# A change to a kernel

A Trainium2 kernel in raw Bass. Each change is traced through the code before it is run; then its result is given, and at the end why.

## The inputs

From the reference program:

~~~python
kernel_name = 'mk_flamingo_gated_d2_seqx_r8_11a623'
~~~

The reference program's inputs, by name, type and shape:

~~~text
x: float32 [16, 128, 128]
ctx_1024: float32 [16, 128, 128]
g_xattn: float32 [2]
g_ffn: float32 [2]
L0_xattn_Wq: float32 [128, 128]
L0_xattn_bq: float32 [128]
L0_xattn_Wk: float32 [128, 128]
L0_xattn_bk: float32 [128]
L0_xattn_Wv: float32 [128, 128]
L0_xattn_bv: float32 [128]
L0_xattn_Wo: float32 [128, 128]
L0_xattn_bo: float32 [128]
L0_ffn_router_w: float32 [128, 8]
L0_ffn_router_b: float32 [8]
L0_ffn_w1: float32 [8, 128, 1024]
L0_ffn_w2: float32 [8, 512, 128]
L1_xattn_w_q: float32 [128, 128]
L1_xattn_w_k: float32 [128, 128]
L1_xattn_w_v: float32 [128, 128]
L1_xattn_w_o: float32 [128, 128]
L1_ffn_W1: float32 [8, 128, 512]
L1_ffn_b1: float32 [8, 512]
L1_ffn_W2: float32 [8, 512, 128]
L1_ffn_b2: float32 [8, 128]
~~~

## The kernel

This version passes the check below. Parts that the changes do not touch are left out, as marked.

~~~python
import numpy as np
import concourse.bass as bass
from concourse import mybir
from contextlib import ExitStack
class Chain:
    def __init__(self, eng, sem):
        self.eng, self.sem, self.k = eng, sem, 0
    def link(self, ins):
        ins.then_inc(self.sem, 1)
        self.k += 1
        self.eng.wait_ge(self.sem, self.k)
def wait(eng, sem, count):
    if count > 0:
        eng.wait_ge(sem, count)
FFN = (512, 512)
def build(nc, A, out):
# ... lines 17 to 19 left out
    NB, T, D = A["x"].shape
    H, HD = 16, 8
    NE = A["rw"].shape[1]
# ... lines 23 to 25 left out
    G, GB = 4, NB // 4
    GT = GB * T
    NTOK = NB * T
    KD = NTOK // T - 1
    K = NE + KD
    KP = K + 1
    TT = NTOK // T
    NI = 2 * TT + NE - 1
    NJ = NI + 1
    BLOCK = 8
    R = 4
    RW = 2 * R
    XR, AHEAD, FIRST = 8, 6, 4
    EPS = 1e-5
# ... lines 40 to 45 stand in the diff
    ROWS = 4
    ONES = 1.0019378662109375
# ... lines 48 to 54 stand in the diff
    def sem(name):
        return ctx.enter_context(nc.semaphore(name))
    def bc(ap, at, n):
        shape = list(ap.shape)
        return ap.unsqueeze(at).broadcast_to(shape[:at] + [n] + shape[at:])
    def scratch(name, shape, dt=f32):
        return nc.dram_tensor(name, shape, dt, kind="Internal").ap()
    with ctx:
# ... lines 63 to 65 left out
        rows_d = {k: scratch(f"rows_{k}_d", (NTOK, 2 * D)) for k in "bd"}
        back_d = scratch("back_d", (NTOK + K * T, D))
        b2pair_d = scratch("b2pair_d", (NE, D))
        bank = [ctx.enter_context(nc.psum_tensor(f"bank{i}", [128, 512], f32)) for i in range(4)]
        pairA = ctx.enter_context(nc.psum_tensor("pairA", [128, 2, 512], f32))
        pairB = ctx.enter_context(nc.psum_tensor("pairB", [128, 2, 512], f32))
# ... lines 72 to 76 left out
        before = sb("before", [128, 128], bf16)
# ... lines 78 to 80 left out
        iota_e = sb("iota_e", [128, NE])
        iota_tile = sb("iota_tile", [1, KD])
        first_of = sb("first_of", [128, NE])
        iota_p = sb("iota_p", [128, T])
        iota_pb = sb("iota_pb", [128, T], bf16)
        place_b = sb("place_b", [128, NB], bf16)
        part = sb("part", [128, 1])
        spare = sb("spare", [128, KP])
# ... lines 89 to 94 stand in the diff
        wq0, wk0, wv0, wo0 = (sb(n, [128, 128]) for n in ("wq0", "wk0", "wv0", "wo0"))
        wq1, wk1, wv1, wo1 = (sb(n, [128, 128]) for n in ("wq1", "wk1", "wv1", "wo1"))
        bqk = sb("bqk", [1, 2, 128])
        bo_row = sb("bo_row", [1, 128])
        bv_col = sb("bv_col", [128, 1])
        rw = sb("rw", [128, NE])
        rb = sb("rb", [128, NE])
        len_row = sb("len_row", [1, 128])
        b2a = sb("b2a", [NE, D])
        b2b = sb("b2b", [NE, D])
        x = sb("x", [128, NB, D])
        xn = sb("xn", [128, NB, D])
        ctx_s = sb("ctx_s", [128, NB, D])
        big = sb("big", [128, NB, 128])
        ctxT = sb("ctxT", [128, NTOK])
        vals = sb("vals", [128, NB, D])
# ... lines 111 to 125 left out
        an = sb("an", [128, D])
# ... lines 127 to 144 left out
        logit = sb("logit", [128, NB, NE])
        lw = sb("lw", [128, 3, NB, NE])
        oh = sb("oh", [128, NB, NE])
        ohb = sb("ohb", [128, NB + 1, NE], bf16)
        r16 = sb("r16", [128, 8, NB])
# ... lines 150 to 156 left out
        ohk = sb("ohk", [128, NB, 3, KP], bf16)
# ... lines 158 to 161 left out
        inv = sb("inv", [128, 4, KP])
        inv_i = sb("inv_i", [128, 2, KP], i32)
# ... lines 164 to 181 left out
        S = {}
        def s(name):
            if name not in S:
                S[name] = sem("s_" + name)
            return S[name]
        PE, DV, AC, SP, PO = [], [], [], [], []
        ch = {}
        def chain(eng, name):
            if name not in ch:
                ch[name] = Chain(eng, s("chain_" + name))
            return ch[name]
# ... lines 193 to 196 left out
        def rstd(eng, c, nth, lo=0, hi=NB):
            me, mo, ve, vo = (st[:, lo:hi, k] for k in (1, 4, 2, 5))
            diff, total, var, y, t, u, mean, nmr = (lnv[:, k, lo:hi] for k in range(8))
            eng.tensor_tensor(diff, me, mo, ALU.subtract)
            eng.tensor_tensor(total, me, mo, ALU.add)
            c.link(eng.tensor_tensor(var, ve, vo, ALU.add))
            eng.tensor_scalar(mean, total, 0.5, None, ALU.mult)
            c.link(eng.tensor_tensor(t, diff, diff, ALU.mult))
            c.link(eng.scalar_tensor_tensor(u, t, D / 4.0, var, ALU.mult, ALU.add))
            c.link(eng.tensor_scalar(var, u, VSCALE / D, VSCALE * EPS, ALU.mult, ALU.add))
            c.link(eng.tensor_scalar(lni[:, lo:hi], var.bitcast(i32), 1, None, ALU.logical_shift_right))
            c.link(eng.tensor_scalar(y.bitcast(i32), lni[:, lo:hi], -1.0, float(GUESS - 2 ** 31), ALU.mult, ALU.add))
            c.link(eng.tensor_tensor(t, y, y, ALU.mult))
            c.link(eng.tensor_tensor(u, t, var, ALU.mult))
            c.link(eng.scalar_tensor_tensor(y, u, -K2, y, ALU.add, ALU.mult))
            c.link(eng.tensor_tensor(t, y, y, ALU.mult))
            c.link(eng.tensor_tensor(u, t, var, ALU.mult))
            c.link(eng.scalar_tensor_tensor(t, u, -10.0 / (3.0 * K1 ** 2), u, ALU.add, ALU.mult))
            c.link(eng.scalar_tensor_tensor(y, t, 5.0 / K1 ** 4, y, ALU.add, ALU.mult))
            eng.scalar_tensor_tensor(nmr, mean, -1.0, y, ALU.mult, ALU.mult).then_inc(s("rstd"), 1)
            eng.wait_ge(s("rstd"), nth)
        def spread(eng, c, lo, hi):
            me, mo, ve, vo = (st[:, lo:hi, k] for k in (1, 4, 2, 5))
            less, diff, total, var, u, mean = (lnv[:, k, lo:hi] for k in (0, 1, 2, 4, 5, 6))
            eng.tensor_tensor(diff, me, mo, ALU.subtract)
            eng.tensor_tensor(total, me, mo, ALU.add)
            c.link(eng.scalar_tensor_tensor(var, ve, D * EPS, vo, ALU.add, ALU.add))
            eng.tensor_scalar(mean, total, 0.5, None, ALU.mult)
            eng.tensor_scalar(less, total, -0.5, None, ALU.mult)
            c.link(eng.scalar_tensor_tensor(u, diff, 0.25, diff, ALU.mult, ALU.mult))
            eng.scalar_tensor_tensor(var, var, 1.0 / D, u, ALU.mult, ALU.add).then_inc(s("spread"), 1)
        def root(eng, nth, lo, hi):
            eng.wait_ge(s("spread"), nth)
# ... lines 230 to 236 stand in the diff
            return eng.activation(xn[:, b, :], x[:, b, :], ACT.Identity, bias=NMR[:, b:b + 1], scale=RSTD[:, b:b + 1])
        xn_made = {name: 0 for name in "DAP"}
        def normalise(nth, who, own=True):
            before_ = dict(xn_made)
            for queue, name, one in ((DV, "D", norm_dve), (AC, "A", norm_act), (PO, "P", norm_dve)):
                mine = [j for j in range(GB) if who[j] == name]
                if not mine:
                    continue
                xn_made[name] += G
                def run(eng, mine=mine, name=name, one=one):
                    eng.wait_ge(s("rstd"), nth)
                    for g in range(G):
                        for j in mine:
                            i = one(eng, g * GB + j)
                        i.then_inc(s(f"xn{name}"), 1)
                if own or name != "D":
                    queue.append(run)
            def ready(eng, g):
                for name in sorted(set(who)):
                    eng.wait_ge(s(f"xn{name}"), before_[name] + g + 1)
            return ready
        def warm(eng, bank_, n):
            for _ in range(n):
                eng.matmul(bank_, onesb[:, :], fill_b[:, :], start=True, stop=True)
        def load_x(eng, g):
            eng.dma_start(x[:, g * GB:(g + 1) * GB, :], A["x"][g * GB:(g + 1) * GB].rearrange("b t d -> t b d")).then_inc(s(f"x_in{g}"), 16)
        def loads_sp(eng):
            for g in range(G // 2):
                load_x(eng, g)
            for n, t in (("wv0", wv0), ("wo0", wo0), ("wq0", wq0), ("wk0", wk0)):
                eng.dma_start(t[:, :], A[n]).then_inc(s("w0"), 16)
            eng.dma_start(bqk[:, 0, :], A["bq"]).then_inc(s("w0"), 16)
            eng.dma_start(bqk[:, 1, :], A["bk"]).then_inc(s("w0"), 16)
            eng.dma_start(bo_row[:, :], A["bo"]).then_inc(s("w0"), 16)
            eng.dma_start(bv_col[:, :], A["bv"]).then_inc(s("w0"), 16)
            for n, t in (("wk1", wk1), ("wv1", wv1), ("wq1", wq1), ("wo1", wo1)):
                eng.dma_start(t[:, :], A[n]).then_inc(s("w1"), 16)
            eng.dma_start(rw[:, :], A["rw"]).then_inc(s("w1"), 16)
            eng.dma_start(rb[:, :], A["rb"].broadcast_to((128, NE))).then_inc(s("w1"), 16)
            eng.dma_start(b2a[:, :], A["b2"]).then_inc(s("w1"), 16)
            eng.dma_start(b2b[0:NE - 1, :], A["b2"][1:NE, :]).then_inc(s("w1"), 16)
            eng.dma_start(b2b[NE - 1:NE, :], A["b2"][0:1, :]).then_inc(s("w1"), 16)
# ... lines 279 to 284 left out
        first_weights(A["wts0"], range(3))
        def loads_act(eng):
            for g in range(G // 2, G):
                load_x(eng, g)
            eng.dma_start(gates[:, :], A["gates"].broadcast_to((128, 4))).then_inc(s("gates"), 16)
            for g in range(G):
                eng.dma_start(ctx_s[:, g * GB:(g + 1) * GB, :], A["ctx"][g * GB:(g + 1) * GB].rearrange("b t d -> t b d")).then_inc(s(f"ctx{g}"), 16)
            eng.wait_ge(s("gates"), 16)
            eng.activation(tg[:, :], gates[:, :], ACT.Tanh).then_inc(s("tg"), 1)
        AC.append(loads_act)
        def consts(eng):
# ... lines 296 to 299 left out
            eng.affine_select(out=ident[:, :], in_=ident[:, :], compare_op=ALU.not_equal, fill=1.0,
                              base=0, pattern=[[-1, 128]], channel_multiplier=1).then_inc(s("first_consts"), 1)
# ... lines 302 to 305 left out
            eng.memset(len_row[:, :], float(T))
            eng.wait_ge(s("c0"), 2)
            eng.affine_select(out=onehot_b[:, :, :], in_=onehot_b[:, :, :], compare_op=ALU.not_equal, fill=1.0,
                              base=0, pattern=[[1, NB], [-1, NB]], channel_multiplier=0).then_inc(s("first_consts"), 1)
            eng.memset(before[:, :], 1.0)
            eng.iota(iota_e[:, :], pattern=[[1, NE]], base=0, channel_multiplier=0, allow_small_or_imprecise_dtypes=True)
            eng.iota(iota_tile[:, :], pattern=[[1, KD]], base=0, channel_multiplier=0, allow_small_or_imprecise_dtypes=True)
            eng.iota(first_of[:, :], pattern=[[-T, NE]], base=T * (NE - 1), channel_multiplier=0, allow_small_or_imprecise_dtypes=True)
            eng.iota(iota_p[:, :], pattern=[[1, T]], base=0, channel_multiplier=0, allow_small_or_imprecise_dtypes=True)
            eng.iota(iota_pb[:, :], pattern=[[1, T]], base=0, channel_multiplier=0, allow_small_or_imprecise_dtypes=True)
            eng.iota(part[:, :], pattern=[[0, 1]], base=0, channel_multiplier=1, allow_small_or_imprecise_dtypes=True)
            eng.iota(spare[:, :], pattern=[[T, KP]], base=NTOK, channel_multiplier=1, allow_small_or_imprecise_dtypes=True)
# ... lines 318 to 323 stand in the diff
            eng.wait_ge(s("c0"), 3)
            eng.affine_select(out=two_of[:, 1:2], in_=two_of[:, 1:2], compare_op=ALU.not_equal, fill=1000.0,
                              base=1 - TT, pattern=[[0, 1]], channel_multiplier=1)
            eng.affine_select(out=before[:, :], in_=before[:, :], compare_op=ALU.is_gt, fill=0.0,
                              base=0, pattern=[[1, 128]], channel_multiplier=-1)
# ... lines 329 to 344 left out
        PO.append(consts)
        def a_stats(eng):
            c = chain(eng, "dve")
            for b in range(NB):
                if b % GB == 0:
                    eng.wait_ge(s(f"x_in{b // GB}"), 16)
                i = stats(eng, slice(b, b + 1))
            c.link(i)
            rstd(eng, c, RSTD_A)
        DV.append(a_stats)
        def a_weights(eng):
            eng.wait_ge(s("first_consts"), 3)
            eng.tensor_tensor(ohr[:, :, :], onehot_b[:, :, :], bc(RSTD, 2, NB), ALU.mult).then_inc(s("ohr"), 1)
        DV.append(a_weights)
        def a_csum(eng):
            for g in range(G):
                eng.wait_ge(s("ctxT"), g + 1)
# ... lines 362 to 365 left out
        def a_pe(eng):
# ... lines 367 to 369 left out
            for g in range(G):
                eng.wait_ge(s(f"ctx{g}"), 16)
                if g >= 2:
                    eng.wait_ge(s("ctxT"), g - 1)
# ... lines 374 to 393 left out
            eng.wait_ge(s("ctxT"), G)
# ... lines 395 to 401 left out
        def a_act(eng):
            for g in range(G):
                eng.wait_ge(s("ctxTp"), g + 1)
                eng.activation(ctxT[:, g * GT:(g + 1) * GT], bank[g % 2], ACT.Copy).then_inc(s("ctxT"), 1)
            eng.wait_ge(s("a_products"), XSUM)
            eng.activation(sums[:, :], bank[4][0:NB, 0:D], ACT.Copy).then_inc(s("sums"), 1)
# ... lines 408 to 411 left out
            eng.activation(bvo[:, :], bank[3][:, 128:256], ACT.Copy, scale=tg[:, 0:1]).then_inc(s("wvo"), 1)
            eng.wait_ge(s("a_products"), SUMST)
            eng.activation(sumsT[:, 0, :], bank[5][:, 0:NB], ACT.Copy).then_inc(s("sumsT"), 1)
            eng.activation(wo1[:, :], wo1[:, :], ACT.Copy, scale=tg[:, 1:2])
            for g in range(G):
# ... lines 417 to 420 left out
                eng.activation(parts[:, g, 0, :], bank[g], ACT.Copy).then_inc(s("k1"), 1)
# ... lines 422 to 437 left out
        def a_pool(eng):
            eng.wait_ge(s("wvo"), 1)
            eng.wait_ge(s("a_products"), XSUM)
            eng.tensor_tensor(x[:, :, :], x[:, :, :], bc(bvo[:, :], 1, NB), ALU.add).then_inc(s("xb"), 1)
        PO.append(a_pool)
        def a_sp(eng):
# ... lines 444 to 447 left out
            for g in range(G):
                eng.dma_start(big[:, g * GB:(g + 1) * GB, :], src[:, g * GB:(g + 1) * GB, :]).then_inc(s(f"ctx{g}"), 16)
        SP.append(a_sp)
        first_weights(A["wts0"], range(3, NE))
        def k_act(eng):
            for g in range(G):
                eng.wait_ge(s("kr1"), g + 1)
                eng.activation(parts[:, g, 1, :], res[:, g % 2, :], ACT.Copy).then_inc(s("k2"), 1)
        AC.append(k_act)
        def k_dve(eng):
            def rest(g):
                eng.wait_ge(s("k2"), g + 1)
                eng.tensor_tensor(parts[:, g, 2, :], res[:, g % 2, :], parts[:, g, 1, :], ALU.subtract).then_inc(s("kp"), 1)
            for g in range(G):
# ... lines 462 to 465 left out
                eng.tensor_tensor(res[:, g % 2, :], bank[g], parts[:, g, 0, :], ALU.subtract).then_inc(s("kr1"), 1)
            rest(G - 2)
            rest(G - 1)
        DV.append(k_dve)
        def k_sp(eng):
            for g in range(G):
# ... lines 472 to 477 left out
        def ctxmix_pe(eng):
            def mixed(g):
# ... lines 480 to 482 left out
                for j in range(GB):
                    i = eng.matmul(bank[6 + g % 2][:, j * D:(j + 1) * D], gt[:, g % 2, j * T:(j + 1) * T], wvo[:, :], start=True, stop=True)
                i.then_inc(s("mix"), 1)
            for g in range(G):
# ... lines 487 to 489 left out
                for j in range(GB):
                    b = g * GB + j
                    i = eng.matmul(bank[4 + g % 2][:, j * T:(j + 1) * T], ctx_s[:, b, :], big[:, b, :], start=True, stop=True)
# ... lines 493 to 495 left out
            mixed(G - 1)
        PE.append(ctxmix_pe)
        def ctxmix_act(eng):
            for g in range(G):
                eng.wait_ge(s("gtp"), g + 1)
                if g >= 2:
# ... lines 502 to 507 stand in the diff
                eng.wait_ge(s("mix"), g + 1)
                v = x[:, g * GB:(g + 1) * GB, :].rearrange("p b d -> p (b d)")
                eng.tensor_tensor(v, bank[6 + g % 2], v, ALU.add).then_inc(s("x1"), 1)
# ... lines 511 to 517 stand in the diff
                for deco, steps in ((block.tensor, PE), (block.vector, DV), (block.scalar, AC), (block.sync, SP), (block.gpsimd, PO)):
                    def body(eng, steps=steps):
                        for f in steps:
                            f(eng)
                    deco(body)
        def nearest(eng, c, dst, src):
            c.link(eng.tensor_scalar(dst, src, ROUND, -ROUND, ALU.add, ALU.add))
# ... lines 525 to 548 stand in the diff
        def x1_out(eng):
            for g in range(G):
                eng.wait_ge(s("x1"), g + 1)
                row_out(eng, "b", g, 1, x)
        SP.append(x1_out)
        def rank_pe(nth):
            def pe(eng):
                eng.wait_ge(s("oh"), nth)
                eng.matmul(bank[3][:, 0:(NB + 1) * NE], before[:, :], ohb[:, :, :].rearrange("p b e -> p (b e)"), start=True, stop=False)
                for b in range(NB):
                    i = eng.matmul(bank[3][:, (b + 1) * NE:(NB + 1) * NE].rearrange("p (b e) -> p b e", e=NE), onesb[:, :],
                                   bc(ohb[:, b, :], 1, NB - b), start=False, stop=(b == NB - 1))
                if nth == 2:
                    eng.wait_ge(s("less"), 1)
                    eng.matmul(bank[2][:, 0:NE], onesb[:, :], less_s[:, 1:1 + NE], start=True, stop=True)
                    i = eng.matmul(bank[3][:, 0:NB * NE].rearrange("p (b e) -> p b e", e=NE), onesb[:, :],
                                   bc(less_s[:, 0:NE], 1, NB), start=False, stop=True, skip_group_check=True)
                i.then_inc(s("rank"), 1)
            PE.append(pe)
        def xn_out(tag, xn_ready):
            def sp(eng):
                for g in range(G):
                    xn_ready(eng, g)
                    row_out(eng, tag, g, 0, xn)
# ... lines 573 to 579 stand in the diff
                floor_div(eng, c, cnt[:, 0, :], cnt[:, 1, :], bank[3][:, NB * NE:(NB + 1) * NE], T, T - 1)
                c.link(eng.tensor_scalar(pre[:, 0, 4:4 + NE], cnt[:, 0, :], -1.0, 0.0, ALU.add, ALU.max))
                for n, d in enumerate((1, 2, 4)):
                    c.link(eng.tensor_tensor(pre[:, n + 1, 4:4 + NE], pre[:, n, 4:4 + NE], pre[:, n, 4 - d:4 + NE - d], ALU.add))
# ... lines 584 to 609 stand in the diff
                eng.tensor_copy(te_i[:, 1, :], te_r[:, 2, :]).then_inc(s("te"), 1)
                c.link(eng.tensor_scalar(inv[:, 1, :], inv[:, 0, :], -1.0, 1.0, ALU.mult, ALU.add))
                c.link(eng.tensor_tensor(inv[:, 2, :], inv[:, 1, :], spare[:, :], ALU.mult))
                eng.tensor_tensor(inv_i[:, 1, :], inv[:, 3, :], inv[:, 2, :], ALU.add).then_inc(s("scatter"), 1)
            DV.append(dve)
            def act(eng):
                eng.wait_ge(s("tile"), 1)
                eng.activation(ohk[:, :, 1, :], ohk[:, :, 0, :], ACT.Copy, scale=part[:, 0:1]).then_inc(s("hotk"), 1)
            AC.append(act)
            def pe2(eng):
                eng.wait_ge(s("hotk"), 1)
                eng.wait_ge(s("hotb"), 1)
                for b in range(NB):
                    if b % (NB // 2) == 0:
                        eng.wait_ge(s("hot"), 1 + b // (NB // 2))
                    i = eng.matmul(bank[4][:, 0:3 * KP], ohp[:, b, :], ohk[:, b, :, :].rearrange("p a k -> p (a k)"),
                                   start=(b == 0), stop=(b == NB - 1))
                i.then_inc(s("inv"), 1)
                warm(eng, bank[5], WARM[3])
            PE.append(pe2)
            xn_out("b", xn_ready)
        def route_d(xn_ready):
# ... lines 632 to 634 left out
            base, crossed, first, back = of_tile[:, 0:2], of_tile[:, 2:4], of_tile[:, 4:5], of_tile[:, 5:6]
            expert, wrap, away, low, gate = (job[:, k, :] for k in range(5))
            at_tile, at_back, segTp, of_job = bank[3][0:1, 0:NJ], bank[3][0:1, 64:64 + NJ], bank[3][0:TT, 128:128 + T], bank[3][:, 256:256 + NJ]
            def dve(eng):
                c = chain(eng, "dve")
                eng.wait_ge(s("rank"), 2)
                rank = bank[3][:, 0:NB * NE].rearrange("p (b e) -> p b e", e=NE)
                c.link(eng.tensor_tensor(lw[:, 2, :, :], rank, oh[:, :, :], ALU.mult))
                slot, q, tile = (r16[:, k, :] for k in (0, 6, 7))
                c.link(eng.reduce_sum(slot, lw[:, 2, :, :], AX))
                floor_div(eng, c, tile, q, slot, T)
                eng.tensor_tensor(ohk[:, :, 0, 0:KT], bc(iota_p[:, 0:KT], 1, NB), bc(tile, 2, KT), ALU.is_equal).then_inc(s("tile"), 1)
                eng.scalar_tensor_tensor(place_b[:, :], tile, -float(T), slot, ALU.mult, ALU.add).then_inc(s("tile"), 1)
                eng.wait_ge(s("tile"), 3)
                eng.tensor_tensor(ohk[:, :, 2, 0:KT], ohk[:, :, 0, 0:KT], bc(iota_pb[:, 0:NB], 2, KT), ALU.mult).then_inc(s("hotb"), 1)
                eng.wait_ge(s("tile"), 4)
                for half in (slice(0, NB // 2), slice(NB // 2, NB)):
                    eng.tensor_tensor(ohp[:, half, :], bc(iota_pb[:, :], 1, NB // 2), bc(place_b[:, half], 2, T), ALU.is_equal).then_inc(s("hot"), 1)
# ... lines 653 to 658 left out
                eng.wait_ge(s("inv"), 2)
                c.link(eng.tensor_copy(inv[:, 0:2, 0:KT], bank[4][:, 0:2 * KT].rearrange("p (a k) -> p a k", a=2)))
                eng.scalar_tensor_tensor(inv_i[:, 0, 0:KT], inv[:, 1, 0:KT], float(T), inv[:, 0, 0:KT], ALU.mult, ALU.add).then_inc(s("gather"), 1)
# ... lines 662 to 668 left out
                eng.tensor_tensor(begun[:, 2, :], begun[:, 0, :], begun[:, 1, :], ALU.subtract).then_inc(s("job_made"), 1)
# ... lines 670 to 679 left out
                eng.tensor_scalar(segT[:, :], segTp, back, None, ALU.subtract).then_inc(s("job_made"), 1)
# ... lines 681 to 686 left out
            def act(eng):
                eng.wait_ge(s("tile"), 3)
                eng.activation(ohk[:, :, 1, 0:KT], ohk[:, :, 0, 0:KT], ACT.Copy, scale=part[:, 0:1]).then_inc(s("hotk"), 1)
            AC.append(act)
            def pe2(eng):
                eng.wait_ge(s("hotk"), 2)
                eng.wait_ge(s("hotb"), 2)
                for b in range(NB):
                    if b % (NB // 2) == 0:
                        eng.wait_ge(s("hot"), 3 + b // (NB // 2))
                    i = eng.matmul(bank[4][:, 0:2 * KT].rearrange("p (a k) -> p a k", a=2), ohp[:, b, :], ohk[:, b, 1:3, 0:KT],
                                   start=(b == 0), stop=(b == NB - 1))
                i.then_inc(s("inv"), 1)
                warm(eng, bank[5], WARM[7])
# ... lines 701 to 703 left out
                warm(eng, bank[5], WARM[8])
# ... lines 705 to 708 left out
                warm(eng, bank[5], WARM[9])
            PE.append(pe2)
# ... lines 711 to 714 left out
                self.k, self.r, self.turn = k, k % R, k // R
                self.x, self.first, self.last, self.bank = k % XR, k == 0, k == K - 1, k % 2
            def plus(self, d):
                return Tile(self.k + d)
        def tiles(step):
            def run(eng):
# ... lines 721 to 734 stand in the diff
                if g >= 2:
                    eng.wait_ge(s("xbT"), g - 1)
                for j in range(GB):
                    i = eng.transpose(bank[g % 2][:, j * T:(j + 1) * T], xn[:, g * GB + j, :], ident[:, :])
                i.then_inc(s("xbTp"), 1)
                if g >= 1:
                    logits(g - 1)
# ... lines 742 to 768 stand in the diff
            eng.tensor_scalar(maxp[:, :], r16[:, 5, :], tg[:, 2:3], None, ALU.mult).then_inc(s("maxp"), 1)
        DV.append(b_dve)
        route_b(ready_b)
        SP.append(k_sp)
        def experts_b(wts, meanwhile):
# ... lines 774 to 781 left out
            def fetch(eng, slot, e):
                eng.dma_start(wring[:, slot, 0:W0], wts[e].rearrange("a p w -> (a p) w")).then_inc(w_in[slot], 16)
            def weights(eng, t):
# ... lines 785 to 788 left out
                slot, use = ring(t)
                e = eng.value_load(te_i[0:1, 0, t.k - NE:t.k - NE + 1], min_val=0, max_val=NE - 1)
                wait(eng, n["yp"], t.k - RW + 1)
                fetch(eng, slot, ds(e, 1))
            SP.append(tiles(weights))
            SP.append(meanwhile)
            def turn_over(eng, t):
                wait(eng, n["xT"], t.k)
                wait(eng, *row_in(t))
                eng.transpose(bank[0][:, 0:T], xt[:, t.x, 0:D], ident[:, :]).then_inc(n["xTp"], 1)
            def up(eng, t):
                slot, use = ring(t)
                wait(eng, n["xT"], t.k + 1)
                wait(eng, n["act"], t.k - 1)
                wait(eng, w_in[slot], (use + 1) * 16)
                P = (pairA, pairB)[t.bank]
# ... lines 805 to 809 left out
            def down(eng, t):
                slot, use = ring(t)
# ... lines 812 to 874 left out
            def gather(eng, t):
                wait(eng, n["y"], t.k - XR + 1)
                eng.indirect_dma_start(out=xt[:, t.x, :], out_offset=None, in_=rows_d["b"],
                                       in_offset=bass.IndirectOffsetOnAxis(ap=inv_i[:, 0, t.k:t.k + 1], axis=0)).then_inc(xt_in[t.x], 16)
# ... lines 879 to 892 left out
            def pool(eng):
                eng.wait_ge(s("gather"), 1)
                eng.wait_ge(s("rows_b"), 16 * 2 * G)
# ... lines 896 to 906 left out
            def sp_back(eng):
# ... lines 908 to 910 left out
                for g in range(G):
                    eng.dma_start(x[:, g * GB:(g + 1) * GB, :], v[:, g * GB:(g + 1) * GB, :]).then_inc(s(f"x_in{g}"), 16)
            SP.append(sp_back)
        def experts_d(wts, gate):
# ... lines 915 to 927 left out
            def job_block(engine, row, k):
                _, values = nc.values_load_multi_w_load_instructions(
# ... lines 930 to 943 left out
            def turn_over(eng, t):
                wait(eng, n["xT"], t - 1)
                wait(eng, *row_in(t))
                eng.transpose(bank[0][:, t % 2 * T:(t % 2 + 1) * T], xs[:, t, 0:D], ident[:, :]).then_inc(n["xTp"], 1)
            def up(eng, i, tau):
# ... lines 949 to 952 left out
                P = (pairA, pairB)[i % 2]
# ... lines 954 to 1003 left out
            def add_job(eng, i, tau):
# ... lines 1005 to 1008 left out
                eng.scalar_tensor_tensor(kept, bank[1 + i % 2][:, 0:D], gate[:, i:i + 1], kept, ALU.mult, ALU.add).then_inc(n["y"], 1)
            def add_b2(eng, t):
                wait(eng, n["y"], last_job(t) - 1)
                wait(eng, b2_in[t % R], 16 * (t // R + 1))
                eng.tensor_tensor(xs[:, t, D:2 * D], xs[:, t, D:2 * D], b2r[:, t % R, :], ALU.add).then_inc(s("xb2"), 1)
# ... lines 1014 to 1030 left out
            def gather(eng, t):
                eng.indirect_dma_start(out=xs[:, t, :], out_offset=None, in_=rows_d["d"],
                                       in_offset=bass.IndirectOffsetOnAxis(ap=inv_i[:, 0, t:t + 1], axis=0)).then_inc(xt_in[t % XR], 16)
# ... lines 1034 to 1036 left out
            def scatter(eng, t):
                wait(eng, n["y"], last_job(t) + 1)
                wait(eng, s("xb2"), t + 1)
                eng.indirect_dma_start(out=out.rearrange("b t d -> (b t) d"), out_offset=bass.IndirectOffsetOnAxis(ap=inv_i[:, 0, t:t + 1], axis=0),
                                       in_=xs[:, t, D:2 * D], in_offset=None).then_inc(s("y_out_d"), 16)
            def pool(eng):
                eng.wait_ge(s("gather"), 2)
                eng.wait_ge(s("rows_d"), 16 * 2 * G)
# ... lines 1045 to 1063 left out
        def load_ones(eng, slot):
            eng.dma_start(kslot[slot][SK:SM, :, :], kslot[0][SK:SM, :, :]).then_inc(s("ones"), 16)
# ... lines 1066 to 1076 left out
        def early_keys(eng):
            eng.wait_ge(s("kparts_d"), 16 * 4 * G)
# ... lines 1079 to 1090 left out
        def ready_c(eng, k):
            eng.wait_ge(s("xnA"), xn_before["A"] + (1, 2, 4, 8, 12)[k])
            if k < 3:
                eng.wait_ge(s("xnD"), xn_before["D"] + (1, 2, 4)[k])
# ... lines 1095 to 1100 left out
        def q_transposes(eng, k):
# ... lines 1102 to 1108 left out
            for j in range(n):
                i = eng.transpose(t_bank(k)[:, j * T:(j + 1) * T], xn[:, b + j, :], ident[:, :])
            i.then_inc(s("xcTp"), 1)
        def q_product(eng, k):
# ... lines 1113 to 1116 left out
            eng.matmul(p_bank(k)[:, 0:n * T], wq1[:, :], big[:, b:b + n, :].rearrange("p b t -> p (b t)"), start=True, stop=True)\
               .then_inc(s("qproj"), 1)
        def q_copy(eng, k):
            b, n = CHUNKS[k]
            eng.wait_ge(s("xcTp"), k + 1)
            eng.activation(big[:, b:b + n, :].rearrange("p b t -> p (b t)"), t_bank(k)[:, 0:n * T], ACT.Copy).then_inc(s("xcT"), 1)
        def q_first(eng, k):
            g, mine, w = cols(k)
            eng.wait_ge(s("qproj"), k + 1)
            eng.activation(parts[:, g, 0, mine], p_bank(k)[:, 0:w], ACT.Copy, scale=QS).then_inc(s("q1"), 1)
        def q_rest(eng, k):
# ... lines 1128 to 1131 left out
            eng.scalar_tensor_tensor(res[:, k % 2, 0:w], p_bank(k)[:, 0:w], QS, parts[:, g, 0, mine], ALU.mult, ALU.subtract)\
               .then_inc(s("qr1"), 1)
        def q_second_pool(eng, k):
            g, mine, w = cols(k)
            eng.wait_ge(s("qr1"), k + 1)
            eng.tensor_copy(parts[:, g, 1, mine], res[:, k % 2, 0:w]).then_inc(s("q2"), 1)
        def q_third(eng, k):
# ... lines 1139 to 1146 stand in the diff
            warm(eng, bank[7], WARM[10])
            q_transposes(eng, 2)
            warm(eng, bank[7], WARM[11])
            q_product(eng, 2)
            warm(eng, bank[7], WARM[5])
        PE.append(q_pe)
        def normal(eng, *batches):
            for b in batches:
                norm_act(eng, b).then_inc(s("xnA"), 1)
        def q_act(eng):
            eng.activation(gt[:, 0, 0:1], zeros[:, 0:1], ACT.Exp)
            eng.wait_ge(s("rstd"), RSTD_C0)
            normal(eng, 1, 3)
            for k in range(FIRST_CHUNKS):
                q_copy(eng, k)
                q_first(eng, k)
            eng.wait_ge(s("rstd"), RSTD_C1)
            normal(eng, 6, 7)
            q_copy(eng, 2)
            q_first(eng, 2)
# ... lines 1167 to 1177 stand in the diff
            def take(g):
                eng.wait_ge(s(f"x_in{g}"), 32)
                for j in range(GB):
                    i = stats(eng, slice(g * GB + j, g * GB + j + 1))
                return i
# ... lines 1183 to 1189 stand in the diff
            q_rest(eng, 0)
# ... lines 1191 to 1197 stand in the diff
            c.link(take(3))
            spread(eng, c, 2 * GB, NB)
            q_rest(eng, 2)
            q_third(eng, 2)
        DV.append(q_dve)
        LAG, OPEN = 11, 4
# ... lines 1204 to 1270 left out
        def x3_out(eng):
            for g in range(G):
                eng.wait_ge(s("x3"), (g + 1) * GB)
# ... lines 1274 to 1284 left out
        def c_pe(eng):
# ... lines 1286 to 1290 left out
            def step(eng, at):
# ... lines 1292 to 1302 left out
                if at.on(4):
# ... lines 1304 to 1308 left out
                    if at.unit(4) > NU - OPEN:
                        eng.wait_ge(s("P"), at.unit(4) - 1)
                    else:
                        wait(eng, s("P"), at.unit(4))
# ... lines 1313 to 1315 left out
                if at.on(5):
                    u = at.half(5)
                    wait(eng, s("P"), at.unit(4))
# ... lines 1319 to 1352 left out
                if at.u % 2 == 0 and at.on(10):
                    wait(eng, s("anT"), at.batch(8))
                    eng.matmul(bank[3][:, T:T + D], anT[:, :], wo1[:, :], start=True, stop=True).then_inc(s("proj"), 1)
            units(step)(eng)
        PE.append(c_pe)
        def c_act(eng):
            def step(eng, at):
                if at.u in FIRST_AT:
                    q_first(eng, FIRST_AT[at.u])
                if at.u % 2 == 1 and at.on(7):
                    wait(eng, s("O"), at.unit(5))
                    wait(eng, s("oT"), at.batch(7))
                    eng.activation(osb[:, :], bank[1][:, 0:2 * T], ACT.Copy).then_inc(s("osb"), 1)
                if at.on(4):
                    wait(eng, s("ST"), at.unit(3))
                    wait(eng, s("O"), at.unit(5))
                    eng.activation(prob[:, at.half(4), :, :].rearrange("p h t -> p (h t)"), turned_in(at.unit(4))[:, :, :].rearrange("p a t -> p (a t)"), ACT.Exp)\
                       .then_inc(s("P"), 1)
                if at.on(1):
                    wait(eng, s("mT"), at.unit(0))
                    wait(eng, s(f"mrow_in{at.unit(1) % ROWS}"), 16 * (at.unit(1) // ROWS))
                    eng.activation(mrow[:, at.unit(1) % ROWS, :], mTp, ACT.Copy).then_inc(s("mrow"), 1)
# ... lines 1375 to 1378 left out
                if at.u % 2 == 1 and at.on(9):
                    wait(eng, s("anTp"), at.batch(7))
                    wait(eng, s("proj"), at.batch(9))
                    eng.activation(anT[:, :], bank[3][:, 0:T], ACT.Copy).then_inc(s("anT"), 1)
            units(step)(eng)
        AC.append(c_act)
        def c_dve(eng):
            def step(eng, at):
# ... lines 1387 to 1402 left out
                if at.u % 2 == 0 and at.on(10):
                    wait(eng, s("proj"), at.batch(8))
                    xb = x[:, at.batch(10):at.batch(10) + 1, :].rearrange("p a d -> p (a d)")
                    eng.tensor_tensor(xb, bank[3][:, T:T + D], xb, ALU.add).then_inc(s("x3"), 1)
# ... lines 1407 to 1411 left out
        def c_pool(eng):
            c = chain(eng, "pool")
            eng.wait_ge(s("v"), G)
            def step(eng, at):
                if at.u in SECOND_POOL_AT:
                    q_second_pool(eng, SECOND_POOL_AT[at.u])
                if at.on(0):
# ... lines 1419 to 1426 left out
                    eng.tensor_tensor(mp[:, 2, :], rest, mp[:, 1, :], ALU.subtract).then_inc(s("mparts"), 1)
# ... lines 1428 to 1441 left out
        def d_dve(eng):
# ... lines 1443 to 1456 left out
            eng.tensor_tensor(ohb[:, 0:NB, :], bc(iota_e[:, :], 1, NB), bc(d_, 2, NE), ALU.is_equal).then_inc(s("oh"), 1)
# ... lines 1458 to 1461 left out
            for g in range(G):
                norm_dve(eng, g * GB + GB - 1).then_inc(s("xnD"), 1)
# ... lines 1464 to 1499 left out
~~~

## The check

Each version is built for the chip and then run in the instruction-level simulator with its race detector on. The run must end, and the outputs must be finite and agree with the reference within bounds. A version can fail by a data race, a semaphore race, a deadlock, NaN or inf, wrong values, a read of memory that it has not written, or a refusal by the build. The simulator fills memory that was never written with NaN and refuses most reads of bytes that still belong to an earlier tile.

## Change 1, to the kernel above

~~~diff
--- before.py
+++ after.py
@@ -40,6 +40,7 @@
     GUESS, K1, K2 = 0x5F1FFFF9, 0.703952253, 2.38924456
     VSCALE = (0.375 * K1 ** 5) ** -2
     ROUND = 1.5 * 2.0 ** 23
+    MIDDLE = (T - 1) / 2
     PARTS = 3
     SK = PARTS * PARTS * HD
     SM = SK + PARTS
@@ -48,7 +49,8 @@
     HU = H // 2
     NU = 2 * NB
     VW = 16
-    WARM = (20, 22, 30, 10, 44, 12, 3, 3, 2, 4, 6, 2)
+    WARM = (20, 22, 18, 10, 18, 12, 3, 3, 2, 4, 6, 2)
+    V_WARM = (20,)
     ctx = ExitStack()
     def sb(name, shape, dt=f32):
         return ctx.enter_context(nc.sbuf_tensor(name, shape, dt))
@@ -89,6 +91,7 @@
         edge = sb("edge", [128, 2])
         two_of = sb("two_of", [128, 2])
         slot_of = sb("slot_of", [128, TT])
+        tile_at = sb("tile_at", [128, KP])
         gates = sb("gates", [128, 4])
         tg = sb("tg", [128, 4])
         half_gate = sb("half_gate", [128, 1])
@@ -230,7 +233,10 @@
             eng.tensor_tensor(lnv[:, 3, lo:hi], lnv[:, 4, lo:hi], neg_half[:, lo:hi], ALU.pow).then_inc(s("root"), 1)
             eng.wait_ge(s("root"), nth)
             eng.tensor_tensor(lnv[:, 7, lo:hi], lnv[:, 0, lo:hi], lnv[:, 3, lo:hi], ALU.mult).then_inc(s("rstd"), 1)
-        RSTD_A, RSTD_B, RSTD_C0, RSTD_C1, RSTD_C, RSTD_D = 1, 2, 3, 4, 5, 6
+        RSTD_A = 1
+        ROOT_B, RSTD_B = (1, 2, 3), (2, 3, 4)
+        ROOT_C, (RSTD_C0, RSTD_C1, RSTD_C) = (4, 5, 6), (5, 6, 7)
+        RSTD_D = 8
         def norm_dve(eng, b):
             return eng.tensor_scalar(xn[:, b, :], x[:, b, :], MEAN[:, b:b + 1], RSTD[:, b:b + 1], ALU.subtract, ALU.mult)
         def norm_act(eng, b):
@@ -318,6 +324,7 @@
             eng.iota(edge[:, :], pattern=[[T, 2]], base=0, channel_multiplier=T, allow_small_or_imprecise_dtypes=True)
             eng.iota(two_of[:, :], pattern=[[2, 2]], base=0, channel_multiplier=2, allow_small_or_imprecise_dtypes=True)
             eng.iota(slot_of[:, :], pattern=[[T, TT]], base=0, channel_multiplier=1, allow_small_or_imprecise_dtypes=True)
+            eng.iota(tile_at[:, :], pattern=[[T, KP]], base=0, channel_multiplier=0, allow_small_or_imprecise_dtypes=True)
             eng.memset(ohb[:, :, :], 0.0)
             eng.memset(pre[:, :, :], 0.0)
             eng.memset(band[:, :], 0.0).then_inc(s("c0"), 1)
@@ -502,6 +509,7 @@
                     eng.wait_ge(s("mix"), g - 1)
                 eng.activation(gt[:, g % 2, :], bank[4 + g % 2], ACT.Copy).then_inc(s("gt"), 1)
         AC.append(ctxmix_act)
+        SPREADS = ((0, 2 * GB), (2 * GB, 3 * GB), (3 * GB, NB))
         def ctxmix_dve(eng):
             eng.wait_ge(s("xb"), 1)
             for g in range(G):
@@ -511,7 +519,10 @@
                 eng.wait_ge(s("x1"), g + 1)
                 for j in range(GB):
                     i = stats(eng, slice(g * GB + j, g * GB + j + 1))
-            chain(eng, "dve").link(i)
+                if g >= 1:
+                    c = chain(eng, "dve")
+                    c.link(i)
+                    spread(eng, c, *SPREADS[g - 1])
         DV.append(ctxmix_dve)
         def emit():
             with nc.Block() as block:
@@ -525,24 +536,17 @@
         def floor_div(eng, c, dst, tmp, src, n, more=0):
             c.link(eng.tensor_scalar(tmp, src, 1.0 / n, (more + 0.5) / n - 0.5, ALU.mult, ALU.add))
             nearest(eng, c, dst, tmp)
-        def values():
-            def v_pe(eng):
-                for g in range(G):
-                    eng.wait_ge(s("xbT"), G)
-                    if g >= 2:
-                        eng.wait_ge(s("v"), g - 1)
-                    for j in range(GB):
-                        i = eng.matmul(bank[g % 2][:, j * 128:(j + 1) * 128], ctxT[:, g * GT + j * T:g * GT + (j + 1) * T], wv1[:, :],
-                                       start=True, stop=True)
-                    i.then_inc(s("vproj"), 1)
-                eng.wait_ge(s("v"), G)
-            PE.append(v_pe)
-            def v_act(eng):
-                for g in range(G):
-                    eng.wait_ge(s("vproj"), g + 1)
-                    eng.activation(vals[:, g * GB:(g + 1) * GB, :],
-                                   bank[g % 2].rearrange("p (b d) -> p b d", b=GB), ACT.Copy).then_inc(s("v"), 1)
-            AC.append(v_act)
+        def v_pe(eng):
+            for g in range(G):
+                for j in range(GB):
+                    i = eng.matmul(bank[3 + g][:, j * 128:(j + 1) * 128], ctxT[:, g * GT + j * T:g * GT + (j + 1) * T], wv1[:, :],
+                                   start=True, stop=True)
+                i.then_inc(s("vproj"), 1)
+        def v_act(eng):
+            for g in range(G):
+                eng.wait_ge(s("vproj"), g + 1)
+                eng.activation(vals[:, g * GB:(g + 1) * GB, :],
+                               bank[3 + g].rearrange("p (b d) -> p b d", b=GB), ACT.Copy).then_inc(s("v"), 1)
         def row_out(eng, tag, g, half, src):
             v = rows_d[tag].rearrange("(b t) (w d) -> w t b d", t=T, w=2)[half]
             eng.dma_start(v[:, g * GB:(g + 1) * GB, :], src[:, g * GB:(g + 1) * GB, :]).then_inc(s("rows_" + tag), 16)
@@ -573,7 +577,7 @@
             SP.append(sp)
         def route_b(xn_ready):
             rank_pe(1)
-            values()
+            PE.append(lambda eng: warm(eng, bank[5], V_WARM[0]))
             def dve(eng):
                 c = chain(eng, "dve")
                 eng.wait_ge(s("rank"), 1)
@@ -584,26 +588,26 @@
                 rank = bank[3][:, 0:NB * NE].rearrange("p (b e) -> p b e", e=NE)
                 c.link(eng.scalar_tensor_tensor(cnt[:, 2, :], pre[:, 3, 3:3 + NE], float(T), first_of[:, :], ALU.mult, ALU.add))
                 c.link(eng.scalar_tensor_tensor(lw[:, 0, :, :], rank, float(T), bc(cnt[:, 2, :], 1, NB), ALU.is_ge, ALU.mult))
-                c.link(eng.tensor_tensor(lw[:, 1, :, :], rank, lw[:, 0, :, :], ALU.add))
+                c.link(eng.scalar_tensor_tensor(lw[:, 1, :, :], rank, NE * T - MIDDLE, lw[:, 0, :, :], ALU.add, ALU.add))
                 c.link(eng.tensor_tensor(lw[:, 2, :, :], lw[:, 1, :, :], oh[:, :, :], ALU.mult))
                 c.link(eng.reduce_sum(r16[:, 6, :], lw[:, 2, :, :], AX))
-                c.link(eng.scalar_tensor_tensor(r16[:, 0, :], r16[:, 3, :], float(T), r16[:, 6, :], ALU.mult, ALU.add))
-                slot, q, tile = (r16[:, k, :] for k in (0, 6, 7))
-                floor_div(eng, c, tile, q, slot, T)
-                eng.tensor_tensor(ohk[:, :, 0, :], bc(iota_p[:, 0:KP], 1, NB), bc(tile, 2, KP), ALU.is_equal).then_inc(s("tile"), 1)
-                eng.scalar_tensor_tensor(place_b[:, :], tile, -float(T), slot, ALU.mult, ALU.add).then_inc(s("tile"), 1)
+                slot, start = (r16[:, k, :] for k in (0, 7))
+                c.link(eng.scalar_tensor_tensor(slot, r16[:, 2, :], float(T), r16[:, 6, :], ALU.mult, ALU.add))
+                c.link(eng.tensor_scalar(start, slot, T * ROUND, -T * ROUND, ALU.add, ALU.add))
+                eng.tensor_tensor(ohk[:, :, 0, :], bc(tile_at[:, :], 1, NB), bc(start, 2, KP), ALU.is_equal).then_inc(s("tile"), 1)
+                eng.scalar_tensor_tensor(place_b[:, :], slot, MIDDLE, start, ALU.add, ALU.subtract).then_inc(s("tile"), 1)
                 eng.wait_ge(s("tile"), 1)
                 eng.tensor_tensor(ohk[:, :, 2, :], ohk[:, :, 0, :], bc(iota_pb[:, 0:NB], 2, KP), ALU.mult).then_inc(s("hotb"), 1)
                 eng.wait_ge(s("tile"), 2)
                 for half in (slice(0, NB // 2), slice(NB // 2, NB)):
                     eng.tensor_tensor(ohp[:, half, :], bc(iota_pb[:, :], 1, NB // 2), bc(place_b[:, half], 2, T), ALU.is_equal).then_inc(s("hot"), 1)
+                eng.wait_ge(s("inv"), 1)
+                c.link(eng.tensor_copy(inv[:, 0:2, :], bank[4][:, 0:2 * KP].rearrange("p (a k) -> p a k", a=2)))
+                eng.scalar_tensor_tensor(inv_i[:, 0, :], bank[4][:, 2 * KP:3 * KP], float(T), inv[:, 1, :], ALU.mult, ALU.add).then_inc(s("gather"), 1)
+                eng.scalar_tensor_tensor(inv[:, 3, :], bank[4][:, 2 * KP:3 * KP], float(T), inv[:, 1, :], ALU.mult, ALU.add)
                 c.link(eng.tensor_tensor(te_f[:, :, :], bc(pre[0:1, 3, 4:4 + NE], 1, KD), bc(iota_tile[:, :], 2, NE), ALU.is_le))
                 c.link(eng.reduce_sum(te_r[:, 0, :], te_f[:, :, :], AX))
                 c.link(eng.tensor_scalar(te_r[:, 1, :], te_r[:, 0, :], float(NE - 1), None, ALU.min))
-                eng.wait_ge(s("inv"), 1)
-                c.link(eng.tensor_copy(inv[:, 0:3, :], bank[4][:, 0:3 * KP].rearrange("p (a k) -> p a k", a=3)))
-                c.link(eng.scalar_tensor_tensor(inv[:, 3, :], inv[:, 2, :], float(T), inv[:, 1, :], ALU.mult, ALU.add))
-                eng.tensor_copy(inv_i[:, 0, :], inv[:, 3, :]).then_inc(s("gather"), 1)
                 c.link(eng.tensor_scalar(te_r[:, 0, :], te_r[:, 1, :], float(NE - 1), -float(NE), ALU.is_ge, ALU.mult))
                 c.link(eng.scalar_tensor_tensor(te_r[:, 2, :], te_r[:, 1, :], 1.0, te_r[:, 0, :], ALU.add, ALU.add))
                 eng.tensor_copy(te_i[:, 0, :], te_r[:, 1, :])
@@ -721,14 +725,37 @@
                 for k in range(K):
                     step(eng, Tile(k))
             return run
-        DV.append(lambda eng: rstd(eng, chain(eng, "dve"), RSTD_B))
-        ready_b = normalise(RSTD_B, "DDDA")
+        NORM_B = ("AAPP", "AAPP", "AADD", "ADDD")
+        xn_b = dict(xn_made)
+        for name in xn_made:
+            xn_made[name] += "".join(NORM_B).count(name)
+        def normal_b(eng, name, one, g):
+            eng.wait_ge(s("rstd"), RSTD_B[max(g - 1, 0)])
+            for j in range(GB):
+                if NORM_B[g][j] == name:
+                    one(eng, g * GB + j).then_inc(s(f"xn{name}"), 1)
+        def ready_b(eng, g):
+            for name in "ADP":
+                done = "".join(NORM_B[:g + 1]).count(name)
+                if done:
+                    eng.wait_ge(s(f"xn{name}"), xn_b[name] + done)
+        def norms_pool(eng):
+            root(eng, ROOT_B[0], *SPREADS[0])
+            for g in range(2):
+                normal_b(eng, "P", norm_dve, g)
+            root(eng, ROOT_B[1], *SPREADS[1])
+            root(eng, ROOT_B[2], *SPREADS[2])
+        PO.append(norms_pool)
+        def norms_dve(eng):
+            for g in range(2, G):
+                normal_b(eng, "D", norm_dve, g)
+        DV.append(norms_dve)
         def b_pe(eng):
             warm(eng, bank[2], WARM[2])
             def logits(g):
                 eng.wait_ge(s("xbT"), g + 1)
                 for b in range(g * GB, (g + 1) * GB):
-                    i = eng.matmul(bank[6][:, b * NE:(b + 1) * NE], big[:, b, :], rw[:, :], start=True, stop=True)
+                    i = eng.matmul(bank[2][:, b * NE:(b + 1) * NE], big[:, b, :], rw[:, :], start=True, stop=True)
                 return i
             for g in range(G):
                 ready_b(eng, g)
@@ -742,27 +769,34 @@
             logits(G - 1).then_inc(s("logit"), 1)
         PE.append(b_pe)
         def b_act(eng):
-            for g in range(G):
+            def copied(g):
                 eng.wait_ge(s("xbTp"), g + 1)
                 eng.wait_ge(s("gtp"), G)
                 eng.activation(big[:, g * GB:(g + 1) * GB, :], bank[g % 2].rearrange("p (b t) -> p b t", b=GB), ACT.Copy)\
                    .then_inc(s("xbT"), 1)
+            normal_b(eng, "A", norm_act, 0)
+            normal_b(eng, "A", norm_act, 1)
+            copied(0)
+            normal_b(eng, "A", norm_act, 2)
+            copied(1)
+            copied(2)
+            normal_b(eng, "A", norm_act, 3)
+            copied(3)
             eng.wait_ge(s("shifted"), 1)
             eng.activation(lw[:, 1, :, :], lw[:, 0, :, :], ACT.Exp).then_inc(s("lexp"), 1)
         AC.append(b_act)
         def b_dve(eng):
             c = chain(eng, "dve")
             eng.wait_ge(s("logit"), 1)
-            c.link(eng.tensor_tensor(logit[:, :, :], bank[6][:, 0:NB * NE].rearrange("p (b e) -> p b e", e=NE), bc(rb[:, :], 1, NB), ALU.add))
+            c.link(eng.tensor_tensor(logit[:, :, :], bank[2][:, 0:NB * NE].rearrange("p (b e) -> p b e", e=NE), bc(rb[:, :], 1, NB), ALU.add))
             c.link(eng.reduce_max(r16[:, 1, :], logit[:, :, :], AX))
             eng.tensor_tensor(lw[:, 0, :, :], logit[:, :, :], bc(r16[:, 1, :], 2, NE), ALU.subtract).then_inc(s("shifted"), 1)
             eng.wait_ge(s("consts"), 1)
             c.link(eng.tensor_tensor(oh[:, :, :], logit[:, :, :], bc(r16[:, 1, :], 2, NE), ALU.is_equal))
             c.link(eng.scalar_tensor_tensor(lw[:, 2, :, :], oh[:, :, :], -float(NE), bc(iota_e[:, :], 1, NB), ALU.mult, ALU.add))
             c.link(eng.tensor_reduce(r16[:, 2, :], lw[:, 2, :, :], AX, ALU.min))
-            c.link(eng.tensor_scalar(r16[:, 3, :], r16[:, 2, :], float(NE), None, ALU.add))
-            eng.tensor_tensor(ohb[:, 0:NB, :], bc(iota_e[:, :], 1, NB), bc(r16[:, 3, :], 2, NE), ALU.is_equal).then_inc(s("oh"), 1)
-            c.link(eng.tensor_tensor(oh[:, :, :], bc(iota_e[:, :], 1, NB), bc(r16[:, 3, :], 2, NE), ALU.is_equal))
+            eng.scalar_tensor_tensor(ohb[:, 0:NB, :], bc(iota_e[:, :], 1, NB), -float(NE), bc(r16[:, 2, :], 2, NE), ALU.add, ALU.is_equal).then_inc(s("oh"), 1)
+            c.link(eng.scalar_tensor_tensor(oh[:, :, :], bc(iota_e[:, :], 1, NB), -float(NE), bc(r16[:, 2, :], 2, NE), ALU.add, ALU.is_equal))
             eng.wait_ge(s("lexp"), 1)
             c.link(eng.reduce_sum(r16[:, 4, :], lw[:, 1, :, :], AX))
             c.link(eng.reciprocal(r16[:, 5, :], r16[:, 4, :]))
@@ -1139,8 +1173,11 @@
             g, mine, w = cols(k)
             eng.wait_ge(s("q2"), k + 1)
             eng.tensor_tensor(parts[:, g, 2, mine], res[:, k % 2, 0:w], parts[:, g, 1, mine], ALU.subtract).then_inc(s("qp"), 1)
+        PE.append(v_pe)
+        AC.append(v_act)
         def q_pe(eng):
             warm(eng, bank[7], WARM[4])
+            eng.wait_ge(s("v"), G)
             for k in range(FIRST_CHUNKS):
                 q_transposes(eng, k)
                 q_product(eng, k)
@@ -1167,11 +1204,11 @@
             eng.wait_ge(s("rstd"), RSTD_C)
         AC.append(q_act)
         def q_pool(eng):
-            root(eng, 1, 0, GB)
-            root(eng, 2, GB, 2 * GB)
+            root(eng, ROOT_C[0], 0, GB)
+            root(eng, ROOT_C[1], GB, 2 * GB)
             for k in range(EARLY_CHUNKS):
                 q_second_pool(eng, k)
-            root(eng, 3, 2 * GB, NB)
+            root(eng, ROOT_C[2], 2 * GB, NB)
         PO.append(q_pool)
         def q_dve(eng):
             c = chain(eng, "dve")
@@ -1183,7 +1220,7 @@
             c.link(take(0))
             spread(eng, c, 0, GB)
             c.link(take(1))
-            eng.wait_ge(s("root"), 1)
+            eng.wait_ge(s("root"), ROOT_C[0])
             norm_dve(eng, 0).then_inc(s("xnD"), 1)
             norm_dve(eng, 2).then_inc(s("xnD"), 1)
             spread(eng, c, GB, 2 * GB)
@@ -1191,7 +1228,7 @@
             take(2)
             q_third(eng, 0)
             q_rest(eng, 1)
-            eng.wait_ge(s("root"), 2)
+            eng.wait_ge(s("root"), ROOT_C[1])
             norm_dve(eng, 4).then_inc(s("xnD"), 1)
             norm_dve(eng, 5).then_inc(s("xnD"), 1)
             q_third(eng, 1)
~~~

### Trace

**Step 1. Inventory, in diff order.**
- `MIDDLE = (T - 1) / 2`; `WARM[2]` and `WARM[4]` shrink; `V_WARM` is new.
- New SBUF tile `tile_at` [128, KP], fp32, filled by an `iota` on Pool.
- RSTD and ROOT constants are renumbered.
- `ctxmix_dve` now calls `spread` three times (semaphore `spread`, buffer `lnv`).
- `values()` becomes `v_pe`/`v_act` in banks 3 to 6, moved to just before `q_pe`/`q_act`. A warm on bank 5 takes its old place.
- `route_b`: slot arithmetic, `start`, `inv`, `inv_i` and te order all change.
- B's normalisation becomes `NORM_B` over ACT, Pool and DVE; `ready_b`, `norms_pool` and `norms_dve` are new.
- Logits move from bank 6 to bank 2. `b_act` is interleaved. `r16[3]` is removed and `ohb`/`oh` are formed by `scalar_tensor_tensor`.
- `q_pe` waits `v`; `q_pool` and `q_dve` use `ROOT_C`.

**Step 2. Do the `spread`/`root`/`rstd` counts agree?** A's `rstd` brings `rstd` to 1. B's three spreads make `spread` 1, 2, 3. Pool's `root(eng, ROOT_B[i])` waits for those, makes `root` 1, 2, 3 and `rstd` 2, 3, 4, which is `RSTD_B`. C's spreads give 4, 5, 6, roots 4, 5, 6 and `rstd` 5, 6, 7. D is 8. Each `rstd` increment by Pool follows a `spread` increment by DVE issued after A's, so increments of the two engines are ordered. The counts match.

**Step 3. Are the spread ranges fed?** With GB = 4, `if g >= 1` gives g=1 range (0, 8), g=2 (8, 12), g=3 (12, 16). `c.link(i)` waits on the last stats of the group. Group 0's stats are earlier on the same strict-FIFO engine. `normal_b` waits `RSTD_B[max(g - 1, 0)]`: g=0 and 1 wait 2 (batches 0 to 7), g=2 waits 3, g=3 waits 4. Each wait covers exactly the columns read.

**Step 4. Can B's early writes to `lnv` hit a reader?** DVE writes rows 0, 1, 2, 4, 5, 6 and Pool rows 3 and 7, on disjoint column ranges. Pool's `norm_dve` reads MEAN (DVE, before `spread`) and RSTD (Pool, before `rstd`); ACT reads RSTD and NMR after `rstd`, and transitively after DVE's `x1`. `var` is updated in place after the link of `u`, and `u`'s link also covers the older `less` and `mean`. Some readers of A's statistics are in left-out lines; the printed one, `ohr`, is on DVE and earlier. No conflict shows.

**Step 5. `xn` counts.** "AAPP", "AAPP", "AADD", "ADDD" give A=7, P=4, D=5, total 16. `ready_b` at g=0 waits A+2 and P+2; g=1 A+4, P+4; g=2 A+6, D+2, P+4; g=3 A+7, D+5, P+4. One increment per batch matches. `xn_made` advances by these totals; the definition of `xn_before` is left out.

**Step 6. Does the interleave deadlock?** ACT: norms 0 and 1, copy 0 (needs `xbTp` 1), norm 2, copy 1 (`xbTp` 2), copy 2 (`xbTp` 3), norm 3, copy 3. PE: transposes 0, transposes 1, logits 0 (`xbT` 1), transposes 2 (A+6, `xbT` 1), logits 1 (`xbT` 2), transposes 3 (A+7, `xbT` 2), logits 2, logits 3. Copy 2 needs only transposes 2, which need norm 2, already issued; norm 3 then frees transposes 3. Pool needs only `spread`, driven by DVE's `x1`. DVE's norms 2 and 3 come after all spreads. No cycle.

**Step 7. PSUM banks in B.** Do logits in bank 2 collide? `k_dve` and `k_act` read bank 2 earlier; `ready_b(0)` reaches DVE's `spread`, behind `k_dve`. The warm on bank 2 precedes the logits on the same PE queue, and each logits matmul uses `start=True` on its own columns with nothing left accumulating. DVE's read is linked before `oh`, and `rank_pe(1)` waits `oh`. Transposes into banks 0 and 1 at g=0 and 1 are behind the same chain. Leaving bank 6 also keeps logits 0 away from DVE's `x1` reads. The V_WARM writes to bank 5 follow ACT's last `gt` copy, which fed the mix behind `x1`.

**Step 8. The moved `v`.** `v_pe` writes banks 3, 4, 5, 6 with no wait of its own. Bank 3 was last read, in printed lines, by the rank arithmetic, ahead of `inv`. Banks 4 to 6 appear to be pair halves; the aliasing and the waits in `down` are left out, so the order behind the final `act` read cannot be read here. `q_pe` waits `v` ≥ G before transposing, its bank 7 warm being outside the set. ACT runs `v_act` before `q_act`, so no cycle arises. `c_pool` still waits `v`. The old `v_pe`'s `xbT` wait is covered by `logits(3)`, which waits `xbT` 4 before later bank 0 writes.

**Step 9. Slot arithmetic.** With T=128, MIDDLE = 63.5. `r16[2]` = e − NE. The selected `lw[1]` adds NE·128 − 63.5 once, because `oh` is one-hot. So slot = 128e + rank term − 63.5, exact in fp32. T·ROUND = 1.5·2^30, whose ulp is 128. For place r, the residue r − 63.5 lies within ±63.5, so no tie occurs and `start` = 128·tile. r=0 gives −63.5 and r=127 gives +63.5, both rounding to the same tile. `tile_at` holds 128k, so equality is exact. `place_b` = slot + 63.5 − start = r, exact in bf16. `iota_e - NE == r16[2]` is the old equality, shifted. `tile_at` is written ahead of `consts`, which DVE waits for; that increment itself is left out.

**Step 10. The `inv` change.** `inv[:, 0:2]` is linked; `inv_i[:, 0]` = batch·128 + part, reading one PSUM and one SBUF operand, with an fp32 result converted to int32. The value is the same. `inv[:, 3]` is unlinked, but later links on the FIFO engine precede its reader and the overwrite of `inv[:, 1]`. Its bank 4 read now comes after `gather` is incremented. Could `up(0)` overwrite `pairA` first? `up` waits `xT` 1, which needs the gather DMA, the transpose and a copy. If DVE makes that copy, FIFO order closes it; those lines are left out. If ACT makes it, the order rests on a DMA's roughly 2 µs only. This stays open, though timing is comfortable. The te work moving later blocks nothing `inv` needs.

**Step 11. Operands.** `norm_dve` on Pool uses SBUF only, and `root` on Pool touches only `lnv` and `neg_half`. `tile_at` adds about a hundred bytes per partition. Nothing illegal shows.

**Step 12. Weighing.** No certain fault was found. The riskiest new access is the bank 4 read for `inv[:, 3, :]` after `gather`; `wait(eng, n["xT"], t.k + 1)` in `up` closes it if `xT` is DVE's. Next is `v_pe` in the pair banks behind unseen `down` waits. A pass is the forecast, a race the main alternative.

Verdict before the run: it passes the check (chance of passing: 77 in 100).

### Result

The version passed the check. It also gave the right result on a Trainium2 chip.

## Why change 1 passed

A near version failed with a data race:

~~~text
PsumBankConflict: PSUM bank conflict (core 0): PE WRITE(pairB) and the earlier DVE READ(pairB) both use PSUM bank 6, partitions 0-31, and nothing orders them: the earlier instruction is DVE instruction #73 and engine PE is only synchronized with DVE instructions through #72.
Prior Instruction I-3301 : DVE TensorTensor wait:S[s_mix]>=3 out=[dt.float32@x_set+1024:[[2048, 128], [1, 512]]] in=[dt.float32@pairB_set:[[1024, 128], [1, 512]], dt.float32@x_set+1024:[[2048, 128], [1, 512]]] op=AluOpType.add  update:S[s_x1]++1
[cut]
~~~

From that version to this one:

~~~diff
--- before.py
+++ after.py
@@ -756,5 +756,5 @@
                 eng.wait_ge(s("xbT"), g + 1)
                 for b in range(g * GB, (g + 1) * GB):
-                    i = eng.matmul(bank[6][:, b * NE:(b + 1) * NE], big[:, b, :], rw[:, :], start=True, stop=True)
+                    i = eng.matmul(bank[2][:, b * NE:(b + 1) * NE], big[:, b, :], rw[:, :], start=True, stop=True)
                 return i
             for g in range(G):
@@ -789,5 +789,5 @@
             c = chain(eng, "dve")
             eng.wait_ge(s("logit"), 1)
-            c.link(eng.tensor_tensor(logit[:, :, :], bank[6][:, 0:NB * NE].rearrange("p (b e) -> p b e", e=NE), bc(rb[:, :], 1, NB), ALU.add))
+            c.link(eng.tensor_tensor(logit[:, :, :], bank[2][:, 0:NB * NE].rearrange("p (b e) -> p b e", e=NE), bc(rb[:, :], 1, NB), ALU.add))
             c.link(eng.reduce_max(r16[:, 1, :], logit[:, :, :], AX))
             eng.tensor_tensor(lw[:, 0, :, :], logit[:, :, :], bc(r16[:, 1, :], 2, NE), ALU.subtract).then_inc(s("shifted"), 1)
~~~

The easiest place to break is the first logits write. In `b_pe`, `logits(0)` is issued after the transposes of g=1. `ready_b` for g=0 and g=1 waits only for norms gated by `RSTD_B[max(g - 1, 0)]` = 2. That value follows the first `spread`, issued after DVE's `x1` add of g=1 and before that of g=2. The g=2 add reads `bank[6 + g % 2]`, bank 6, so nothing orders it with `logits(0)`.

The near version wrote the logits to `bank[6]`. Its message names a DVE add with `wait:S[s_mix]>=3` and update `s_x1`, the g=2 add, as instruction #73, while PE is synchronised only through #72. The PE instruction is not named; it is likely `logits(0)`.

Writing `bank[2][:, b * NE:(b + 1) * NE]` and reading `bank[2]` in `b_dve` keeps this right. DVE's last earlier read of bank 2 is in `k_dve`, ahead of `ctxmix_dve` on its queue and so before the first `spread`, which `ready_b` covers. Before the change, bank 6 was protected because `rstd(..., RSTD_B)` ran on DVE after all four adds. The deciding rule is in the message and the PSUM page: two engines must not touch one bank and quadrant unordered.

The trace in hindsight. The forecast was right. Step 7 decided it, saying that leaving bank 6 "keeps logits 0 away from DVE's `x1` reads", but it did not count that `ready_b` covers the adds only through g=1. Step 7 is false in "`k_dve` and `k_act` read bank 2 earlier": `k_act` reads `res[:, g % 2, :]`; the ACT read of `bank[g]` is in `a_act`. Step 12 ranked the bank 4 read after `gather` as the riskiest access; the check found no fault there, and what a near version broke was the choice of logits bank. Steps 8 and 10 rested on left-out lines. The check found no conflict for `v_pe` or for the bank 4 read after `gather`; which lines order them stays unprinted, and one correct chip run does not prove them ordered.

To carry over. When a stage-wide wait is split into per-group waits, recount for each early PSUM write which group's reads the first wait covers, and check that bank for reads by later groups.
